# A change to a kernel

A Trainium2 kernel in raw Bass. Each change is traced through the code before it is run; then its result is given, and at the end why.

## The inputs

The reference program's inputs, by name, type and shape:

~~~text
L0_attn_x: float32 [8, 256, 128]
L0_attn_Wq: float32 [1024, 128]
L0_attn_Wk: float32 [1024, 128]
L0_attn_Wv: float32 [2048, 128]
L0_attn_Wb: float32 [16, 128]
L0_attn_Wa: float32 [16, 128]
L0_attn_A_log: float32 [16]
L0_attn_dt_bias: float32 [16]
L0_attn_Wo: float32 [128, 2048]
L0_attn_conv_q: float32 [1024, 4]
L0_attn_conv_k: float32 [1024, 4]
L0_attn_conv_v: float32 [2048, 4]
L0_ffn_weight: float32 [128, 128]
L1_attn_wq: float32 [128, 128]
L1_attn_wk: float32 [32, 128]
L1_attn_wv: float32 [32, 128]
L1_attn_wo: float32 [128, 128]
L1_ffn_Wr: float32 [8, 128]
L1_ffn_Wg: float32 [8, 512, 128]
L1_ffn_Wu: float32 [8, 512, 128]
L1_ffn_Wd: float32 [8, 128, 512]
~~~

## The kernel

This version passes the check below. Parts that the changes do not touch are left out, as marked.

~~~python
# ... lines 1 to 7 stand in the diff
ALU = mybir.AluOpType
ACT = mybir.ActivationFunctionType
AX = mybir.AxisListType
NB, T, D = 8, 256, 128
H, DK, DV = 16, 64, 128
NE, DFF = 8, 512
NP = NB // 2
NT = 16
GH = 2
NG = H // GH
NJ = GH * 4
NN = NP * NG
RK = 10
LAG = 9
# ... lines 22 to 28 left out
def program(nc, x_d, wqkv_d, conv_d, wab_d, gate_d, wo_d, sgn_d, lay2_d, wex_d,
            ident_d, bmask_d, emask_d, lmask_d, sel_d, reset_d, out_d):
    with ExitStack() as ctx:
        def sb(name, shape, dt=F32):
            return ctx.enter_context(nc.sbuf_tensor(name, shape, dt))
        def sem(name):
            return ctx.enter_context(nc.semaphore(name))
        D2 = [ctx.enter_context(nc.psum_tensor(f"pair{i}", [128, 1024], F32)) for i in range(2)]
        bank = [D2[i // 2][:, 512 * (i % 2):512 * (i % 2) + 512] for i in range(4)]
        bank += [ctx.enter_context(nc.psum_tensor(f"bank{i}", [128, 512], F32)) for i in range(4, 8)]
        X = sb("X", [128, NT, 128])
        ident = sb("ident", [128, 128])
        identb = sb("identb", [128, 128], BF16)
        emask = sb("emask", [128, 256])
        emaskb = sb("emaskb", [128, 2, 128], BF16)
# ... lines 44 to 46 left out
        cst = sb("cst", [128, 1])
        nh = sb("nh", [128, 8])
        conv = sb("conv", [128, 32, 4])
        WQ = sb("WQ", [128, 6144])
# ... lines 51 to 66 stand in the diff
        YP = sb("YP", [128, NJ, 64])
        XP = sb("XP", [128, NJ, 64])
# ... lines 69 to 75 left out
        ones = sb("ones", [128, 32])
        spare = sb("spare", [128, 2])
# ... lines 78 to 83 stand in the diff
        QN = sb("QN", [128, 2, 4, H])
        Vt = sb("V", [128, 4, GH, 4, 128])
        U = sb("U", [128, GH, 4, 128])
# ... lines 87 to 90 left out
        et = sb("et", [128, 2, 512])
        qb = sb("qb", [128, 2, 512])
        xT = sb("xnT", [128, 3, 512])
        xn = sb("xn", [128, 4, 128])
# ... lines 95 to 100 stand in the diff
        lay2 = kyf[:, 0:LAY2]
        awq, awk, awv, awo, wr = (kyf[:, o:o + k] for o, k in ((0, 128), (128, 32), (160, 32), (192, 128), (320, 8)))
# ... lines 103 to 106 left out
        QT = [a.bitcast(BF16).rearrange("p (x m t) -> p x m t", x=2, m=4) for a in (SM[:, 3072:5120], SM[:, 0:2048], WQ[:, 4096:6144])]
# ... lines 108 to 143 left out
        POS = [PPf[:, 280 + 16 * i:296 + 16 * i].bitcast(U32).rearrange("p (k t) -> p k t", k=2) for i in range(2)]
        IW = [PPf[:, 312 + NS * i:312 + NS * i + NS].bitcast(U32) for i in range(2)]
# ... lines 146 to 152 stand in the diff
            sem(f"s_n{n}") for n in ("st", "ag", "var", "rs", "xn", "tr", "xT"))
        s_kproj, s_kcopy, s_ktap, s_kconv, s_kfin, s_ksq, s_ksel = (
            sem(f"s_k{n}") for n in ("proj", "copy", "tap", "conv", "fin", "sq", "sel"))
# ... lines 156 to 164 stand in the diff
        s_u1p, s_u1, s_v2p, s_v2, s_u2p, s_u2 = (sem(f"s_{n}") for n in ("u1p", "u1", "v2p", "v2", "u2p", "u2"))
        s_o, s_osq, s_ot, s_ms, s_mt, s_r1, s_r2, s_wo, s_x = (
            sem(f"s_{n}") for n in ("o", "osq", "ot", "ms", "mt", "r1", "r2", "wo", "x"))
        s_sgn, s_sgp, s_sgx = sem("s_sgn"), sem("s_sgp"), sem("s_sgx")
        s_one = sem("s_one")
        s_pp, s_p1, s_py, s_p2, s_p3, s_vz = (sem(f"s_{n}") for n in ("pp", "p1", "py", "p2", "p3", "vz"))
        s_un, s_em = [sem("s_un0"), sem("s_un1")], [sem("s_em0"), sem("s_em1")]
        s_tp, s_cm, s_ct, s_cq, l_mx, s_sm, s_dc, s_eo, s_xa = (
            sem(n) for n in ("s_tp", "s_cm", "s_ct", "s_cq", "l_mx", "s_sm", "s_dc", "s_eo", "s_xa"))
        RD, RD4 = 34, 17
        s_rp, s_lg, s_rd, s_re, s_rk, s_rkd, s_ix2 = (sem(f"s_{n}") for n in ("rp", "lg", "rd", "re", "rk", "rkd", "ix2"))
        l_sc, l_xs, l_w, l_ys, l_g = (sem("l_sc0"), sem("l_sc1")), [sem(f"l_xs{k}") for k in range(NX)], [sem(f"l_w{k}") for k in range(6)], [
            sem(f"l_ys{k}") for k in range(3)], [sem(f"l_g{k}") for k in range(4)]
        s_et, s_xt, s_g, s_u, s_rg, s_h, s_y, s_ye, s_xo = (sem(f"s_{n}") for n in ("et", "xt", "g", "u", "rg", "h", "y", "ye", "xo"))
        def ct_of(t):
            return (1 - t % 2) * 8 + (t // 2) % 8
        def squares_of(t):
            return (et, vc)[t // 2 % 2][:, t % 2, :] if t < NK0 else kc[:, t % 2, :]
        def ky_of(t):
            return (ky, vy)[t // 2 % 2 if t < NK0 else 0][:, t % 2]
        def kc_of(t):
# ... lines 186 to 191 stand in the diff
            return bank[1 if hh and n < NN - 3 else 6]
        def wbank(n, hh):
# ... lines 194 to 196 left out
        def mask(lv, q):
            return lmask[q, lv:lv + 1, :].to_broadcast([q.stop - q.start, NJ, 64])
# ... lines 199 to 202 left out
        ALL = slice(0, 128)
# ... lines 204 to 206 left out
                  (("at", 0, 1), ("sg", 2, 2), ("at", 1, 1), ("at", 2, 2), ("sg", 3, 0), ("at", 3, 1), ("ex", 0, 0), ("ex", 1, 0),
                   ("ex", 2, 2), ("ex", 3, 1))]
# ... lines 209 to 216 stand in the diff
            if p < NP - 1:
                GAP[NG * p + 21] = ("norm", ("sg", p))
                GAP[NG * p + 22] = ("signed", p)
        GAP[35] = ("norm", ("at", 0))
        GAP[NN + LAG - 1] = ("norm", ("at", 1))
        def gap(s, kind):
            k, v = GAP[s] if s in GAP else (None, None)
# ... lines 224 to 258 left out
        for q, b, per in ((1, 2, 6), (2, 11, 3), (3, 27, 3)):
# ... lines 260 to 334 left out
        def emptied(item):
# ... lines 336 to 344 left out
            if kind == "signed":
                return s_sgx, NP
            return {"router": s_lg, "rank": s_rkd, "T": s_xt, "Y": s_ye, "G": s_rg, "U": s_h}[kind], item[1] + 1
        def free(item):
            k = bank_of(item)
            i = TURNS[k].index(item)
            if i:
# ... lines 352 to 358 stand in the diff
        @block.sync
        def _(e):
            e.dma_start(X[:, :, :], x_d.rearrange("b (c p) d -> p (b c) d", p=128)).then_inc(l_x, 16)
            e.dma_start(ident[:, :], ident_d).then_inc(l_id, 16)
# ... lines 363 to 369 left out
            e.dma_start(lmask[:, :, :], lmask_d[:, 4:6, :]).then_inc(l_mask, 16)
# ... lines 371 to 395 stand in the diff
                    e.dma_start(FB[64 * hh:64 * hh + 64, sl, :],
                                fscr[p % 2, GH * g + hh:GH * g + hh + 1, :].to_broadcast([64, 512])).then_inc(s_fb[sl], 16)
            def blocks(n):
                e.wait_ge(s_am, 6 * n + 6)
# ... lines 400 to 412 left out
            def clear():
                e.wait_ge(s_set, NS_SET - 1)
                z = idle[:, 0:256].bitcast(F32)
                for S in range(2):
                    e.dma_start(xs_d[S].rearrange("(i p) c -> p i c", p=128), z.unsqueeze(1).to_broadcast([128, NS, 128])).then_inc(l_zero, 16)
            def replicate(q, k):
# ... lines 419 to 428 stand in the diff
                        e.wait_ge(s_wo, 2 * NN)
# ... lines 430 to 438 left out
            def item(kind, *a):
# ... lines 440 to 447 left out
                elif kind == "load":
# ... lines 449 to 452 left out
                    else:
                        e.wait_ge(l_rep[3], 16 * len(REP))
                        e.wait_ge(s_p3, 2 * NP)
# ... lines 456 to 470 left out
                elif kind == "out":
# ... lines 472 to 494 stand in the diff
                if n >= NN - 3:
# ... lines 496 to 501 left out
        def _(e):
            def norm(key, b, sm, value):
# ... lines 504 to 507 left out
                if i:
                    e.wait_ge(s_nxT, i)
# ... lines 510 to 513 left out
            def gap_wait(s):
# ... lines 515 to 518 left out
                if key is not None:
                    e.wait_ge(s_nxT, NI[key] + 1)
                p = gap(s, "signed")
                if p is not None:
# ... lines 523 to 537 stand in the diff
                if t % 16 == 0:
                    e.wait_ge(s_nxT, NI["l0", p] + 1)
                if t >= NK0:
                    if t % 2:
                        e.wait_ge(s_vtap, 2 * g + 2)
                    else:
                        e.wait_ge(s_am, 6 * g + 5)
                elif t >= 2:
                    e.wait_ge(s_ktap, t - 1)
# ... lines 547 to 549 left out
            def ksel(t):
# ... lines 551 to 556 left out
                ins.then_inc(s_ksel, 1)
            def gates(p):
                if p:
                    e.wait_ge(s_vV, 2 * (NG * p + 2 - LAG) - 1)
# ... lines 561 to 563 left out
            def vproj(v):
# ... lines 565 to 571 stand in the diff
                    else:
                        e.wait_ge(s_ktap, NK0)
                        gap_wait(LAG)
                e.matmul(vbank(v)[:, :], wqkv[:, ct * 128:(ct + 1) * 128], xT[:, (n // NG) % 3, :],
                         start=True, stop=True).then_inc(s_vproj, 1)
            def vtr(v):
                n, hh = v // 2, v % 2
                if hh:
                    e.wait_ge(s_vV, v)
                    if n + 1 < NN:
                        gap_wait(n + 1 + LAG)
                else:
                    e.wait_ge(s_vtap, v + 1)
                e.wait_ge(s_vfin, v + 1)
                for k in range(4):
                    ins = e.transpose(bank[0][:, k * 128:(k + 1) * 128], vc[:, hh, k * 128:(k + 1) * 128], ident[:, :])
# ... lines 588 to 620 stand in the diff
                    e.wait_ge(s_kfin, 2 * n + 2)
                    e.wait_ge(s_kt, n + 1)
                    e.wait_ge(s_ktap, min(2 * (n + LAG) + 2, 2 * NN))
# ... lines 624 to 627 left out
                if n or i:
                    e.wait_ge(s_am, 6 * n + 2 * i)
# ... lines 630 to 636 left out
                ins.then_inc(s_gk, 1)
# ... lines 638 to 745 left out
            def signed_mm(p, b, sm, value):
# ... lines 747 to 749 left out
                e.wait_ge(s_nxT, NI["sg", p] + 1)
# ... lines 751 to 757 left out
            for t in range(NK0):
# ... lines 759 to 767 left out
                if t == 2:
                    e.wait_ge(s_set, NS_SET - 1)
                    for o in (0, 32, 64):
                        e.matmul(bank[7][o:o + 32, :], identb[:, 0:32], idle[:, :], start=True, stop=True)
                    e.matmul(bank[4][:, :], identb[:, :], idle[:, :], start=True, stop=True)
                if t >= 2:
# ... lines 774 to 781 stand in the diff
                e.wait_ge(*free((kind, q)))
                if kind == "Q":
                    e.wait_ge(l_aw, 16)
                    e.wait_ge(s_nxT, NI["at", q] + 1)
# ... lines 786 to 792 left out
            def unit(ch, q, r):
                f, d, t0 = r % 6, D2[ch], 256 * ch
                if r == 0 and q == 0:
                    e.wait_ge(s_am, 6 * NN)
                    if ch == 0:
                        e.wait_ge(s_vV, 2 * NN)
                        e.wait_ge(s_x, 8 * (NN - 3))
                    else:
                        e.wait_ge(s_exp, 3 * NN)
                        e.wait_ge(s_vtap, 2 * NN)
# ... lines 803 to 840 left out
            def values(kind, ch, q, c):
# ... lines 842 to 851 left out
                for t in range(c + 1):
                    for m in range(4):
                        for g in range(4):
                            a = 3 * (g // 2) + EXPU.index((c, t))
                            ins = e.matmul(bank[5][32 * g:32 * g + 32, o:o + 128],
# ... lines 857 to 859 left out
                                           skip_group_check=True)
# ... lines 861 to 874 left out
            def rank(S):
# ... lines 876 to 879 left out
                for t in range(8):
                    ins = e.matmul(b[:, t + 1:9, :], every, Ab[:, t:t + 1, :].to_broadcast([128, 8 - t, 8]), start=False, stop=t == 7,
                                   skip_group_check=True)
# ... lines 883 to 931 left out
            for s in range(LAG, NN + LAG + 3):
# ... lines 933 to 946 stand in the diff
                if gap(s, "lengths") is not None: lengths(gap(s, "lengths"))
                if gap(s, "gates") is not None: gates(s // NG)
                if gap(s, "norm") is not None: norm(gap(s, "norm"), bank[0], s_vV, 2 * g - 1)
                if gap(s, "signed") is not None: signed_mm(gap(s, "signed"), bank[0], s_vV, 2 * g - 1)
# ... lines 951 to 957 stand in the diff
                elif j < 0: fill(2)
                more(s, 4)
                if has_g: vproj(2 * g)
                if has_j: inv_d(j)
                elif j < 0: fill(2)
                if has_g: vproj(2 * g + 1)
                if has_k and s % NG == NG - 1: ksel(2 * s)
# ... lines 965 to 996 left out
        def _(e):
# ... lines 998 to 1019 left out
            def ksq(t):
                e.wait_ge(s_kfin, t + 1)
                if 4 <= t < NK0:
                    e.wait_ge(s_ksel, t - 3)
                e.activation(squares_of(t).rearrange("p (b t) -> p b t", b=2), KQ[:, (t // 2) % RK, :, t % 2, :], ACT.Square).then_inc(s_ksq, 1)
            def vcopy(v):
# ... lines 1026 to 1028 left out
                else:
                    e.wait_ge(s_kfin, NK0)
                e.activation(vy[:, v % 2, :, 3:259], vbank(v)[:, :].rearrange("p (b t) -> p b t", b=2), ACT.Copy).then_inc(s_vcopy, 1)
                if v >= 2:
                    e.wait_ge(s_vtr, v - 1)
                else:
                    e.wait_ge(s_ksel, NK0)
                e.activation(vc[:, v % 2, :], vbank(v)[:, :], ACT.Copy, scale=conv[:, 16 + v % 16, 3:4]).then_inc(s_vtap, 1)
# ... lines 1037 to 1041 left out
            def vV(v):
# ... lines 1043 to 1046 left out
                e.activation(Vt[:, n % 4, hh, :, :], bank[0][:, :].rearrange("p (t n) -> p t n", t=4), ACT.Copy).then_inc(s_vV, 1)
            def gates1(p):
                a = 6 * p
                e.wait_ge(s_gd, 7 * p + 2)
                e.activation(gE, gB, ACT.Abs).then_inc(s_ga, 1)
                e.activation(gl, gx, ACT.Abs).then_inc(s_ga, 1)
                e.wait_ge(s_ga, a + 1)
                e.activation(gE, gE, ACT.Exp, scale=-1.0).then_inc(s_ga, 1)
                e.wait_ge(s_ga, a + 2)
                e.activation(gl, gl, ACT.Exp, scale=-1.0).then_inc(s_ga, 1)
# ... lines 1057 to 1063 stand in the diff
                e.wait_ge(s_gn, p + 1)
# ... lines 1065 to 1087 stand in the diff
                    e.wait_ge(s_u2p, n)
                e.activation(YF[0:64, :, 0:64], YP[0:64], ACT.Copy).then_inc(s_yfc, 1)
                e.activation(YF[64:128, :, 64:128], YP[64:128], ACT.Copy).then_inc(s_yfc, 1)
            def inv_n(n):
                e.wait_ge(s_ic, n + 1)
                e.activation(PP[64:128], wide(bank[4])[64:128], ACT.Copy, scale=-1.0).then_inc(s_in, 1)
            def inv_o(n):
# ... lines 1095 to 1097 left out
                e.activation(YF[0:64, :, 64:128], wide(bank[5])[0:64], ACT.Copy).then_inc(s_yfo, 1)
            def u1(n):
# ... lines 1100 to 1102 left out
                e.activation(U[:, :, 0:4:2, :], bank[6][:, :].rearrange("p (h b n) -> p h b n", h=GH, b=2), ACT.Copy).then_inc(s_u1, 1)
            def u2(n):
                e.wait_ge(s_u2p, n + 1)
                e.activation(U[:, :, 1:4:2, :], bank[6][:, :].rearrange("p (h b n) -> p h b n", h=GH, b=2), ACT.Copy).then_inc(s_u2, 1)
            def ot(n, hh):
# ... lines 1108 to 1111 left out
                e.activation(OT(n)[:, hh, :], obank(n, hh)[:, :], ACT.Copy).then_inc(s_ot, 1)
# ... lines 1113 to 1115 left out
            for t in range(NK0):
                kcopy(t)
                if t == 2:
                    e.wait_ge(l_gate, 16)
                    e.activation(gate[:, 4:5], gate[:, 0:1], ACT.Exp).then_inc(s_gexp, 1)
                if t == NK0 - 1:
                    lengths2(0)
                if t:
# ... lines 1124 to 1131 stand in the diff
                if t == 13:
                    norm(("l0", 1))
                if t == NK0 - 2:
                    lengths1(0)
            ksilu(NK0 - 1)
            ksq(NK0 - 2)
            ksq(NK0 - 1)
# ... lines 1139 to 1145 stand in the diff
                    e.wait_ge(s_pp, 3 * q + 1)
                    if q:
                        e.wait_ge(l_rep[q - 1], 16 * len(REP))
                    else:
                        e.wait_ge(s_ksel, 2 * NN)
                    e.activation(Q1, bank[bank_of((kind, q))][:, :], ACT.Copy).then_inc(s_p1, 1)
                elif kind == "QQ":
                    q, = a
                    e.wait_ge(s_py, 2 * q + 1)
                    e.activation(Q2, Qy, ACT.Copy).then_inc(s_p2, 1)
                elif kind == "K":
                    q, = a
                    e.wait_ge(s_pp, 3 * q + 2)
                    if q == 0:
                        e.wait_ge(s_gk, 3 * 25)
                    elif q == 1:
                        e.wait_ge(s_vconv, 6 * NN)
                    e.activation(K1[q], bank[bank_of((kind, q))][0:32, :], ACT.Copy).then_inc(s_p1, 1)
                elif kind == "KK":
                    q, = a
                    e.wait_ge(s_py, 2 * q + 2)
                    e.activation(K2, Ky[q], ACT.Copy).then_inc(s_p2, 1)
# ... lines 1168 to 1196 left out
                elif kind == "T":
# ... lines 1198 to 1201 left out
                    e.activation(XST[i % 2], bank[7][:, 0:128], ACT.Copy).then_inc(s_xt, 1)
# ... lines 1203 to 1208 left out
                elif kind == "Y":
# ... lines 1210 to 1213 left out
                    e.activation(YB[i % 3], bank[7][:, 0:128], ACT.Copy).then_inc(s_ye, 1)
# ... lines 1215 to 1218 left out
            for s in range(LAG, NN + LAG + 3):
                g, i, j, w = s - LAG, s - LAG - 1, s - LAG - 2, s - LAG - 3
                has_k, has_g, has_i, has_j, has_w = LAG < s < NN, 0 <= g < NN, 0 <= i < NN, 0 <= j < NN, w >= 0
                has_p = LAG <= s < NN - 1
                has_l, p = s % NG == 0 and LAG < s <= NN, s // NG - 1
                has_e = s % NG == NG - 1 and LAG < s < NN
                if has_g: exp(g, 0)
                if 0 <= j - 1 < NN - 3: ot(j - 1, 0)
                if g == NN: vV(2 * g - 1)
                if has_l: lengths2(p)
                if has_g: exp(g, 1)
# ... lines 1230 to 1236 stand in the diff
                if has_k: ksilu(2 * s)
# ... lines 1238 to 1273 left out
        def _(e):
# ... lines 1275 to 1319 left out
            def kconv(t, taps=range(3)):
                if 0 in taps:
                    e.wait_ge(s_kcopy, t + 1)
                    e.wait_ge(s_ktap, t + 1)
                for k in taps:
                    tap(k2(t), ky_of(t), ct_of(t), s_kconv, t, k)
            def vconv(v):
                e.wait_ge(s_vcopy, v + 1)
                e.wait_ge(s_vtap, v + 1)
                for k in range(3):
# ... lines 1330 to 1337 stand in the diff
            def gates2(p, k):
                d = 7 * p
                if k == 0:
                    e.wait_ge(s_ga, 6 * p + 6)
# ... lines 1342 to 1345 left out
                elif k == 2:
                    e.scalar_tensor_tensor(gE, gB, 0.0, gE, ALU.min, ALU.subtract).then_inc(s_gd, 1)
# ... lines 1348 to 1350 left out
                else:
                    e.wait_ge(s_gd, d + 6)
                    e.tensor_scalar(gc[32:48, :], gE, 0.6931471805599453, None, ALU.add).then_inc(s_gd, 1)
            def lengths1(p):
# ... lines 1355 to 1375 stand in the diff
                AM = AMt[:, n % 3]
                if i == 0 and n >= 3:
                    e.wait_ge(s_o, 2 * (n - 3) + 2)
# ... lines 1379 to 1385 stand in the diff
                else:
                    ins = e.tensor_tensor(AM[:, hh, :, 256:512].rearrange("p b (k t) -> p b k t", k=2),
                                          G[:, :].rearrange("p (b k t) -> p b k t", b=2, k=2),
                                          E.rearrange("p (b t) -> p b t", b=2).unsqueeze(2).to_broadcast([128, 2, 2, 128]), ALU.mult)
                ins.then_inc(s_am, 1)
# ... lines 1391 to 1407 left out
            def inv_y(n, lv):
# ... lines 1409 to 1411 left out
                e.tensor_tensor(y, y, odd(bank[5][:, :]), ALU.subtract).then_inc(s_iy, 1)
# ... lines 1413 to 1423 left out
            def rms(n):
# ... lines 1425 to 1429 left out
                e.scalar_tensor_tensor(RR[:, 0, :, :], ST[:, :, 0].rearrange("p (h t) -> p t h", h=GH), 1.0 / 128,
                                       QN[:, n // NG % 2, :, GH * (n % NG):GH * (n % NG) + GH], ALU.mult, ALU.add).then_inc(s_r1, 1)
# ... lines 1432 to 1446 left out
            e.memset(cst[:, 0:1], 1.0).then_inc(s_set, 1)
# ... lines 1448 to 1454 left out
            e.tensor_copy(identb[:, :], ident[:, :]).then_inc(s_set, 1)
            norm2(("l0", 0))
            e.memset(idle[:, :], 0.0).then_inc(s_set, 1)
            e.memset(ones[:, :], 1.0).then_inc(s_set, 1)
# ... lines 1459 to 1474 stand in the diff
                    gates1(0)
# ... lines 1476 to 1479 left out
                if t == 10:
                    e.wait_ge(s_set, NS_SET)
                    e.wait_ge(l_mask, 64)
                    for k in range(5):
# ... lines 1484 to 1489 stand in the diff
                my = MY[ch].rearrange("p (a m) -> p a m", m=4)
# ... lines 1491 to 1494 left out
                e.scalar_tensor_tensor(my, mx, -1.0, part(0), ALU.mult, ALU.subtract).then_inc(s_tp, 1)
# ... lines 1496 to 1498 left out
                e.tensor_tensor(part(2), my, part(1), ALU.subtract).then_inc(s_cm, 1)
            def route(S, k):
# ... lines 1501 to 1519 left out
                elif k == 2:
                    e.wait_ge(s_rd, then(e.tensor_tensor(EQ, EQ, first.unsqueeze(1).to_broadcast([128, 8, 8]), ALU.mult)))
# ... lines 1522 to 1630 left out
            for s in range(LAG, NN + LAG + 3):
                g, i, j, w = s - LAG, s - LAG - 1, s - LAG - 2, s - LAG - 3
                has_k, has_g, has_i, has_j, has_w = LAG < s < NN, 0 <= g < NN, 0 <= i < NN, 0 <= j < NN, w >= 0
                has_p = LAG <= s < NN - 1
                has_l, p = s % NG == 0 and LAG < s <= NN, s // NG - 1
                has_e = s % NG == NG - 1 and LAG < s < NN
                has_n = s % NG == NG - 1 and s + 1 < NN
                if has_k: kconv(2 * s)
                for it in PREP0.get(s - 1, []):
                    if it[0] != "V": item(*it)
                if has_l: lengths2(p)
                if has_j: inv_p(j, 1)
                if has_g: am(g, 0)
# ... lines 1644 to 1656 stand in the diff
                if has_k: kconv(2 * s + 1, [1])
                if has_j: inv_y(j, 1)
                more(s, 3)
                if has_k: kconv(2 * s + 1, [2])
                if has_g: am(g, 4)
                if has_g: am(g, 5)
# ... lines 1663 to 1685 left out
        def _(e):
# ... lines 1687 to 1695 left out
            norm(("l0", 0))
# ... lines 1697 to 1708 stand in the diff
                if n:
                    e.wait_ge(s_su, c)
                e.memset(diag, -1.0).then_inc(s_su, 1)
                for k in range(14, 0, -1):
                    c += 1
                    e.wait_ge(s_su, c)
                    e.tensor_tensor(tmp[:, :, 0:k, 0:15 - k], sub[:, :, 0:k, k:k + 1].to_broadcast([128, 2, k, 15 - k]),
                                    sub[:, :, k:k + 1, k + 1:16].to_broadcast([128, 2, k, 15 - k]), ALU.mult).then_inc(s_su, 1)
                    c += 1
                    e.wait_ge(s_su, c)
                    e.tensor_tensor(sub[:, :, 0:k, k + 1:16], sub[:, :, 0:k, k + 1:16], tmp[:, :, 0:k, 0:15 - k],
                                    ALU.subtract).then_inc(s_su, 1)
            def scaled(n):
                e.wait_ge(s_fb[n % 2], 32 * (n // 2) + 32)
                e.wait_ge(s_kfin, 2 * n + 2)
                if n >= 2:
# ... lines 1725 to 1730 stand in the diff
                    e.wait_ge(s_p2, 2 * q + 1)
                    if q:
                        e.wait_ge(l_rep[q - 1], 16 * len(REP))
                    e.tensor_tensor(Q3, Qy, Q2, ALU.subtract).then_inc(s_p3, 1)
                elif kind == "KK":
# ... lines 1736 to 1739 left out
                    e.tensor_tensor(K3, Ky[q], K2, ALU.subtract).then_inc(s_p3, 1)
# ... lines 1741 to 1750 left out
                elif kind == "res":
# ... lines 1752 to 1757 left out
                    for k in range(2):
                        e.indirect_dma_start(GB[t % 4][k], None, ys_d[S], bass.IndirectOffsetOnAxis(ap=POS[S][:, k, t % 8:t % 8 + 1], axis=0)).then_inc(
# ... lines 1760 to 1765 stand in the diff
                if w >= 0:
# ... lines 1767 to 1770 left out
                if s == 34:
                    e.wait_ge(s_gd, 7 * NP)
                    e.wait_ge(s_gk, 3 * 24)
# ... lines 1774 to 1777 left out
                if g == NN:
                    e.wait_ge(s_gk, 3 * NN)
                    e.wait_ge(s_vconv, 6 * NN)
                    e.wait_ge(s_vtap, 2 * NN)
                    e.memset(SM[:, 2048:3072].bitcast(BF16), 1.0)
# ... lines 1783 to 1786 left out
                        ins = e.memset(ONESM[:, m, 8 * m:8 * m + 8], 1.0)
# ... lines 1788 to 1793 stand in the diff
                        for it in tick(t):
# ... lines 1795 to 1873 left out
~~~

## The check

Each version is built for the chip and then run in the instruction-level simulator with its race detector on. The run must end, and the outputs must be finite and agree with the reference within bounds. A version can fail by a data race, a semaphore race, a deadlock, NaN or inf, wrong values, a read of memory that it has not written, or a refusal by the build. The simulator fills memory that was never written with NaN and refuses most reads of bytes that still belong to an earlier tile. The race detector takes semaphore waits and drains, with what follows from them, as order. Queue order serves between TensorE's matmuls and transposes, except in the row-tile case below; on another engine it does not order a compute instruction's write after an earlier compute instruction's read, whatever the distance. It also counts as data races, when nothing orders them, two engines on one PSUM bank and 32-partition quadrant, reads included; two matmuls from different row tiles of one tiling mode into one bank and quadrant; and two Pool instructions in which different Q7 cores both read or both write the same 16 partitions, the cores being counted from each operand's start partition. A wait on an engine's compute instruction covers its earlier compute instructions. Most reads of SBUF or PSUM bytes last written under another tensor's name are refused, padding included.

## Change 1, to the kernel above

~~~diff
--- before.py
+++ after.py
@@ -1,7 +1,6 @@
 import concourse.bass as bass
 from concourse import mybir
 from contextlib import ExitStack
-import struct
 F32 = mybir.dt.float32
 BF16 = mybir.dt.bfloat16
 U32 = mybir.dt.uint32
@@ -51,16 +50,14 @@
         wqkv = WQ[:, 0:4096]
         wo = WQ[:, 4096:6144].rearrange("p (h d) -> p h d", h=H)
         SM = sb("SM", [128, 6406])
-        gB, gE = SM[32:48, 0:512], SM[32:48, 512:1024]
+        gB, gE = SM[96:112, 3072:3584], SM[96:112, 3584:4096]
         gx, gl, gc, gn, reset = (SM[0:80, o:o + 512] for o in (3072, 3584, 4096, 4608, 5120))
-        spl = SM[0:80, 5632:6400].bitcast(BF16).rearrange("p (k t) -> p k t", k=3)
         gate = SM[0:80, 6400:6406]
-        fr = SM[32:48, 0:512]
-        nq = SM[64:80, 0:512]
+        fr = SM[96:112, 4096:4608]
+        nq = SM[96:112, 4608:5120]
+        CB = SM[:, 6144:6272].rearrange("p (x t h) -> p x t h", x=2, t=4)
         FB = SM[:, 2048:3072].rearrange("p (s t) -> p s t", s=2)
         KT2 = SM[:, 1024:2048].rearrange("p (s b t) -> p s b t", s=2, b=2)
-        CRt = [SM[o:o + 6, 0:512].bitcast(BF16).rearrange("p (h t) -> p h t", h=GH) for o in (0, 96)]
-        DRt = [SM[o:o + 6, 512:1024].bitcast(BF16).rearrange("p (h t) -> p h t", h=GH) for o in (0, 96)]
         KQ = sb("KQ", [128, RK, 2, 2, 256])
         AMt = sb("AM", [128, 3, GH, 2, 768])
         YF = sb("YF", [128, NJ, 128])
@@ -78,6 +75,7 @@
         ST = sb("ST", [128, 8, 32])
         scratch = nc.dram_tensor("scratch", (4, 12, 32, 32), F32, kind="Internal").ap()
         fscr = nc.dram_tensor("fscr", (2, H, 512), F32, kind="Internal").ap()
+        dscr = nc.dram_tensor("dscr", (2, H, 512), F32, kind="Internal").ap()
         xs_d = [nc.dram_tensor(f"xs{i}", (NS * 128, 128), F32, kind="Internal").ap() for i in range(2)]
         ys_d = [nc.dram_tensor(f"ys{i}", (NS * 128, 128), F32, kind="Internal").ap() for i in range(2)]
         PP = sb("PP", [128, NJ, 64])
@@ -95,6 +93,7 @@
         st = sb("st", [128, 2, 40])
         RR = sb("RR", [128, 2, 4, GH])
         sgn = sb("sgn", [128, 128])
+        ER = [SM[:, 0:512], SM[:, 512:1024], SM[:, 5632:6144], et[:, 0, :], et[:, 1, :]]
         KQf, AMf, Vf = flat(KQ[:, :, :, :, :]), flat(AMt[:, :, :, :, :]), flat(Vt[:, :, :, :, :])
         YFf, kyf, vyf, etf, qbf = flat(YF[:, :, :]), flat(ky[:, :, :, :]), flat(vy[:, :, :, :]), flat(et[:, :, :]), flat(qb[:, :, :])
         Uf, kcf, vcf = flat(U[:, :, :, :]), flat(kc[:, :, :]), flat(vc[:, :, :])
@@ -146,7 +145,6 @@
         (l_x, l_id, l_wq, l_cv, l_wab, l_gate, l_mask, l_wo) = (
             sem(f"l_{n}") for n in ("x", "id", "wq", "cv", "wab", "gate", "mask", "wo"))
         l_aw, l_zero, l_rep = sem("l_aw"), sem("l_zero"), [sem(f"l_rep{q}") for q in range(NP)]
-        s_rows = [sem("s_rows0"), sem("s_rows1")]
         s_out = sem("s_out")
         s_set, s_zero, s_gexp = sem("s_set"), sem("s_zero"), sem("s_gexp")
         s_nst, s_nag, s_nvar, s_nrs, s_nxn, s_ntr, s_nxT = (
@@ -156,9 +154,9 @@
         s_vproj, s_vcopy, s_vtap, s_vconv, s_vfin, s_vtr, s_vV = (
             sem(f"s_v{n}") for n in ("proj", "copy", "tap", "conv", "fin", "tr", "V"))
         s_gab, s_gd, s_ga, s_gn, s_gl, s_gs = (sem(f"s_g{n}") for n in ("ab", "d", "a", "n", "l", "s"))
-        s_ge, s_gk, s_exp, s_am = (sem(f"s_{n}") for n in ("ge", "gk", "exp", "am"))
+        s_mk, s_gk, s_exp, s_am = (sem(f"s_{n}") for n in ("mk", "gk", "exp", "am"))
         s_fr, s_fw, s_kt, s_nq, s_qp, s_qn = (sem(f"s_{n}") for n in ("fr", "fw", "kt", "nq", "qp", "qn"))
-        s_fb = [sem("s_fb0"), sem("s_fb1")]
+        s_fb, s_fd = [sem("s_fb0"), sem("s_fb1")], [sem(f"s_fd{i}") for i in range(3)]
         s_bi, s_su, s_tt, s_i0, s_iy, s_ix, s_ia, s_ip, s_ib, s_ic, s_in, s_id, s_yfd, s_yfo, s_yfc = (
             sem(f"s_{n}") for n in ("bi", "su", "tt", "i0", "iy", "ix", "ia", "ip", "ib", "ic", "in", "id", "yfd", "yfo", "yfc"))
         s_bo = [sem(f"s_bo{a}") for a in range(4)]
@@ -186,6 +184,8 @@
             return (kc, qb)[t // 2 % 2 if t < NK0 else 0][:, t % 2, :]
         def kbank(t):
             return bank[t % 2 if t < NK0 else 3 - t % 2]
+        def lengths_bank(p):
+            return bank[0 if p else 5]
         def vbank(v):
             return bank[2 * (v % 2)]
         def obank(n, hh):
@@ -209,8 +209,8 @@
         NI = {(a, i): k for k, (a, i, _, _, _) in enumerate(NORMS)}
         GAP = {}
         for p in range(NP):
-            GAP[NG * p + LAG] = ("lengths", p)
             if p:
+                GAP[NG * p + NG] = ("lengths", p)
                 GAP[NG * p + 2] = ("gates", p)
             if 1 <= p < NP - 1:
                 GAP[NG * p + 7] = ("norm", ("l0", p + 1))
@@ -352,7 +352,6 @@
                 return emptied(TURNS[k][i - 1])
             return {0: (s_em[0], 12 * NP), 4: (s_x, 8 * NN), 6: (s_r1, NN), 7: (s_nq, NP)}[k]
         NS_SET = 8
-        ONES = struct.unpack("f", struct.pack("I", 0x3F803F80))[0]
         NSU = 29
         NK0 = 2 * LAG + 2
         block = ctx.enter_context(nc.Block())
@@ -371,25 +370,39 @@
             e.dma_start(reset, reset_d).then_inc(l_mask, 16)
             e.dma_start(wo, wo_d).then_inc(l_wo, 16)
             e.dma_start(sgn[:, :], sgn_d).then_inc(l_wo, 16)
-            e.wait_ge(s_zero, 5)
-            def rows(n):
-                p, g, sl = n // NG, n % NG, n % 2
-                src, dst = slice(g * GH, g * GH + GH), slice(64 + g * GH, 64 + g * GH + GH)
-                e.wait_ge(s_gs, 3 * p + 3)
-                if n >= 2:
-                    e.wait_ge(s_ge, 3 * (n - 2) + 3)
-                for r in range(3):
-                    e.dma_start(CRt[sl][r:r + 1, :, :], spl[src, r, :]).then_inc(s_rows[sl], 16)
-                    e.dma_start(DRt[sl][3 + r:4 + r, :, :], spl[dst, r, :]).then_inc(s_rows[sl], 16)
+            e.wait_ge(s_zero, 3)
             def factors(p):
-                e.wait_ge(s_fr, p + 1)
+                e.wait_ge(s_gs, p + 1)
                 if p >= 2:
                     e.wait_ge(s_kt, NG * (p - 1))
+                    e.wait_ge(s_mk, 3 * NG * (p - 1))
+                e.dma_start(dscr[p % 2], gn[64:80, :]).then_inc(s_fw, 16)
+                e.wait_ge(s_fr, p + 1)
                 e.dma_start(fscr[p % 2], fr).then_inc(s_fw, 16)
+            def exponents(n):
+                p, h = n // NG, GH * (n % NG)
+                if n % NG == 0:
+                    e.wait_ge(s_fw, 32 * p + 32)
+                d = dscr[p % 2, h:h + GH, :]
+                for i in range(3):
+                    q = 3 * n + i
+                    if q >= 5:
+                        e.wait_ge(s_am, 2 * (q - 4))
+                    elif q >= 3:
+                        e.wait_ge(s_ksel, NK0)
+                    if n:
+                        e.wait_ge(s_mk, 3 * (n - 1) + i + 1)
+                    if i < 2:
+                        rows = d[:, 256 * i:256 * i + 256]
+                    else:
+                        rows = d.rearrange("h (b t) -> (h b) t", b=2)[:, 128:256]
+                    w = 256 if i < 2 else 128
+                    e.dma_start(ER[q % 5].rearrange("p (x t) -> p x t", t=w),
+                                rows.unsqueeze(0).to_broadcast([128, 512 // w, w])).then_inc(s_fd[i], 16)
             def spread(n):
                 p, g, sl = n // NG, n % NG, n % 2
                 if g == 0:
-                    e.wait_ge(s_fw, 16 * p + 16)
+                    e.wait_ge(s_fw, 32 * p + 32)
                 if n >= 2:
                     e.wait_ge(s_kt, n - 1)
                 for hh in range(GH):
@@ -419,10 +432,11 @@
                 side, jj, gp = REP[k]
                 if k == 0:
                     if q == 0:
-                        e.wait_ge(s_gs, 3 * NP)
+                        e.wait_ge(s_fw, 32 * NP)
+                        e.wait_ge(s_qp, NP)
                         e.wait_ge(s_one, 1)
                     elif q == 1:
-                        e.wait_ge(s_ge, 3 * NN)
+                        e.wait_ge(s_am, 6 * NN)
                         e.wait_ge(s_gk, 3 * NN)
                         e.wait_ge(s_one, 3)
                     elif q == 2:
@@ -472,23 +486,14 @@
                     t, = a
                     e.wait_ge(s_xo, 2 * t + 2)
                     e.dma_start(out_d[t // 2, (t % 2) * 128:(t % 2) * 128 + 128, :], X[:, t, :]).then_inc(s_out, 16)
-            def rows_first():
-                for r in range(3):
-                    if r < 2:
-                        e.wait_ge(s_gl, 2 + r)
-                    else:
-                        e.wait_ge(s_gs, 3)
-                    e.dma_start(CRt[0][r:r + 1, :, :], spl[0:GH, r, :]).then_inc(s_rows[0], 16)
-                    e.dma_start(DRt[0][3 + r:4 + r, :, :], spl[64:64 + GH, r, :]).then_inc(s_rows[0], 16)
             factors(0)
-            rows_first()
+            exponents(0)
             spread(0)
-            rows(1)
             spread(1)
             for n in range(NN):
                 if n and n + 1 < NN: spread(n + 1)
+                if n + 1 < NN: exponents(n + 1)
                 blocks(n)
-                if 0 < n < NN - 1: rows(n + 1)
                 if n % NG == NG - 2 and n + 2 < NN: factors((n + 2) // NG)
                 if n == 2: clear()
                 if n == 24: weights()
@@ -523,15 +528,19 @@
                     e.wait_ge(s_sgx, p + 1)
                 p = gap(s, "lengths")
                 if p is not None:
-                    e.wait_ge(s_qn, p + 1)
+                    e.wait_ge(s_qn, 2 * p + 2)
             def lengths(p):
                 e.wait_ge(s_nq, p + 1)
+                e.wait_ge(s_gs, p + 1)
                 if p:
-                    e.wait_ge(s_vV, 2 * NG * p - 1)
+                    e.wait_ge(s_vV, 2 * (NG * p + NG - LAG) - 1)
                 else:
-                    e.wait_ge(s_ktap, NK0)
+                    e.wait_ge(s_nxT, 2)
+                b = lengths_bank(p)
                 for k in range(4):
-                    ins = e.matmul(bank[0][:, k * 16:k * 16 + 16], nq[:, k * 128:(k + 1) * 128], ident[64:80, 64:80], start=True, stop=True)
+                    e.matmul(b[:, k * 16:k * 16 + 16], nq[:, k * 128:(k + 1) * 128], ident[96:112, 96:112], start=True, stop=True)
+                for k in range(4):
+                    ins = e.matmul(b[:, 64 + k * 16:64 + k * 16 + 16], gn[0:16, k * 128:(k + 1) * 128], ident[0:16, 0:16], start=True, stop=True)
                 ins.then_inc(s_qp, 1)
             def kproj(t):
                 p, g = t // 16, t // 2 - LAG - 1
@@ -565,7 +574,9 @@
                 n, hh = v // 2, v % 2
                 ct = 16 + v % 16
                 if hh:
-                    e.wait_ge(s_exp, 3 * n + 3)
+                    e.wait_ge(s_ktap, min(2 * (n + LAG) + 2, 2 * NN))
+                    if n:
+                        e.wait_ge(s_vtap, v - 1)
                 else:
                     if n:
                         e.wait_ge(s_vV, v)
@@ -588,33 +599,6 @@
                 ins.then_inc(s_vtr, 1)
             def spans(i):
                 return [(i, 0, 0, 512)] if i < 2 else [(0, 128, 0, 256), (1, 128, 256, 256)]
-            def decay(n, i):
-                q, sl = 3 * n + i, n % 2
-                CR, DR = CRt[sl], DRt[sl]
-                if i == 0:
-                    e.wait_ge(s_rows[sl], 96 * (n // 2 + 1))
-                if q:
-                    e.wait_ge(s_exp, q)
-                if i == 0 and n:
-                    e.wait_ge(s_vtap, 2 * n)
-                    e.wait_ge(s_ktap, min(2 * (n + LAG) + 2, 2 * NN))
-                if i < 2:
-                    e3 = bank[2][:, :].rearrange("p (h t) -> p h t", h=GH)
-                    for hh in range(GH):
-                        e.matmul(e3[:, hh, :], CR[0:6, hh, i * 256:i * 256 + 128], DR[0:6, hh, i * 256:i * 256 + 256],
-                                 start=hh == 0, stop=False, skip_group_check=True)
-                    ins = e.matmul(e3[:, :, 0:128], identb[:, :], emaskb[:, 1:2, :].to_broadcast([128, GH, 128]), start=False, stop=True,
-                                   skip_group_check=True)
-                else:
-                    e4 = bank[2][:, :].rearrange("p (h b t) -> p h b t", h=GH, b=2)
-                    for hh in range(GH):
-                        for b in range(2):
-                            o = b * 256 + 128
-                            e.matmul(e4[:, hh, b, :], CR[0:6, hh, o:o + 128], DR[0:6, hh, o:o + 128],
-                                     start=hh + b == 0, stop=False, skip_group_check=True)
-                    ins = e.matmul(e4, identb[:, :], emaskb[:, 1:2, :].unsqueeze(1).to_broadcast([128, GH, 2, 128]), start=False, stop=True,
-                                   skip_group_check=True)
-                ins.then_inc(s_ge, 1)
             def gram(n, i):
                 m = n % RK
                 if i == 0:
@@ -774,8 +758,9 @@
                     fill(2)
             for t in range(NK0 - 4, NK0):
                 ksel(t)
+            lengths(0)
             e.wait_ge(l_wo, 32)
-            e.wait_ge(s_zero, 5)
+            e.wait_ge(s_zero, 3)
             def prep(kind, q):
                 b = bank[bank_of((kind, q))]
                 x = NORMS[NI["at", q]][4]
@@ -933,14 +918,12 @@
                 g, i, j, w = s - LAG, s - LAG - 1, s - LAG - 2, s - LAG - 3
                 has_k, has_g, has_i, has_j, has_w = LAG < s < NN, 0 <= g < NN, 0 <= i < NN, 0 <= j < NN, w >= 0
                 has_p = LAG <= s < NN - 1
-                if has_g: decay(g, 0)
                 if g == NN: vtr(2 * g - 1)
                 more(s, 0)
                 if has_j: inv_a(j, 1)
                 elif j < 0: fill(2)
                 more(s, 1)
                 if has_g: gram(g, 0)
-                if has_g: decay(g, 1)
                 if has_w: squares(w)
                 more(s, 2)
                 if has_g: gram(g, 1)
@@ -951,7 +934,6 @@
                 if has_j: inv_b(j, 1)
                 elif j < 0: fill(4)
                 more(s, 3)
-                if has_g: decay(g, 2)
                 if has_g: gram(g, 2)
                 if 0 < g < NN: vtr(2 * g - 1)
                 if has_j: inv_c(j)
@@ -1057,7 +1039,7 @@
             def gates2(p):
                 a = 6 * p
                 e.wait_ge(s_ga, a + 3)
-                e.activation(gE, gE, ACT.Ln, bias=cst[32:48, 0:1]).then_inc(s_ga, 1)
+                e.activation(gE, gE, ACT.Ln, bias=cst[96:112, 0:1]).then_inc(s_ga, 1)
                 e.wait_ge(s_ga, a + 4)
                 e.activation(gl, gl, ACT.Ln, bias=cst[0:80, 0:1]).then_inc(s_ga, 1)
             def lengths1(p):
@@ -1065,23 +1047,24 @@
                 e.activation(gn, gn, ACT.Ln).then_inc(s_gl, 1)
             def lengths2(p):
                 if p:
-                    e.wait_ge(s_rows[0], 96 * 4 * p)
-                    e.wait_ge(s_rows[1], 96 * 4 * p)
-                    e.wait_ge(s_fw, 16 * p)
-                e.wait_ge(s_gs, 3 * p + 1)
+                    e.wait_ge(s_fw, 32 * p)
+                e.wait_ge(s_gs, p + 1)
                 e.activation(fr, gn[32:48, :], ACT.Exp).then_inc(s_fr, 1)
-                e.activation(spl[:, 0, :], gn, ACT.Copy).then_inc(s_gl, 1)
-            def lengths3(p):
-                e.wait_ge(s_gs, 3 * p + 2)
-                e.activation(spl[:, 1, :], gn, ACT.Copy).then_inc(s_gl, 1)
             def exp(n, i):
-                q = 3 * n + i
-                e.wait_ge(s_ge, q + 1)
-                if q >= 2:
-                    e.wait_ge(s_am, 2 * q - 2)
-                else:
-                    e.wait_ge(s_ksel, NK0)
-                e.activation(et[:, q % 2, :], bank[2][:, :], ACT.Exp).then_inc(s_exp, 1)
+                p, h = n // NG, GH * (n % NG)
+                E = ER[(3 * n + i) % 5]
+                if i == 0:
+                    e.wait_ge(s_qn, 2 * p + 2)
+                e.wait_ge(s_mk, 3 * n + i + 1)
+                for hh in range(GH):
+                    if i < 2:
+                        a = E[:, 256 * hh:256 * hh + 256]
+                        ins = e.activation(a, a, ACT.Exp, bias=CB[:, p % 2, 2 * i, h + hh:h + hh + 1])
+                    else:
+                        for b in range(2):
+                            a = E[:, 256 * hh + 128 * b:256 * hh + 128 * b + 128]
+                            ins = e.activation(a, a, ACT.Exp, bias=CB[:, p % 2, 2 * b + 1, h + hh:h + hh + 1])
+                ins.then_inc(s_exp, 1)
             def inv_yf(n):
                 e.wait_ge(s_iy, 2 * n + 2)
                 if n:
@@ -1124,8 +1107,6 @@
                     ksilu(t - 1)
                 if t >= 2:
                     ksq(t - 2)
-                if t == NK0 - 1:
-                    lengths3(0)
                 if t == 5:
                     gates1(0)
                     gates2(0)
@@ -1139,7 +1120,7 @@
             exp_ahead()
             e.wait_ge(l_wo, 32)
             e.activation(sgn[:, :], sgn[:, :], ACT.Sign).then_inc(s_sgn, 1)
-            e.wait_ge(s_zero, 5)
+            e.wait_ge(s_zero, 3)
             def item(kind, *a):
                 if kind == "Q":
                     q, = a
@@ -1230,7 +1211,6 @@
                 more(s, 0)
                 more(s, 1)
                 if gap(s, "norm") is not None: norm(gap(s, "norm"))
-                if has_l: lengths3(p)
                 more(s, 2)
                 if has_g: exp(g, 2)
                 more(s, 3)
@@ -1330,8 +1310,6 @@
                     tap(v2(v), vy[:, v % 2], 16 + v % 16, s_vconv, v, k)
             def gates1(p):
                 e.wait_ge(s_gab, 2 * p + 2)
-                if p:
-                    e.wait_ge(s_fw, 16 * p)
                 b = bank[0 if p else 2]
                 e.tensor_scalar(gx, b[0:80, :], gate[:, 1:2], None, ALU.add).then_inc(s_gd, 1)
                 e.tensor_copy(gB, b[96:112, :]).then_inc(s_gd, 1)
@@ -1355,21 +1333,18 @@
                 e.wait_ge(s_ksel, 16 * p + 16)
                 if p:
                     e.wait_ge(s_qp, p)
+                    e.wait_ge(s_fw, 32 * p)
                 e.tensor_scalar(nq, bank[7][64:80, :], 1e-12, 1e-6, ALU.max, ALU.mult).then_inc(s_nq, 1)
                 e.tensor_scalar(gn, bank[7][0:80, :], 1e-12, None, ALU.max).then_inc(s_gn, 1)
             def lengths(p):
                 e.wait_ge(s_qp, p + 1)
-                e.tensor_copy(QN[:, p % 2], bank[0][:, 0:64].rearrange("p (t h) -> p t h", t=4)).then_inc(s_qn, 1)
+                b = lengths_bank(p)
+                e.tensor_copy(QN[:, p % 2], b[:, 0:64].rearrange("p (t h) -> p t h", t=4)).then_inc(s_qn, 1)
+                e.tensor_copy(CB[:, p % 2], b[:, 64:128].rearrange("p (t h) -> p t h", t=4)).then_inc(s_qn, 1)
             def lengths2(p):
-                e.wait_ge(s_gl, 3 * p + 1)
+                e.wait_ge(s_gl, p + 1)
                 e.wait_ge(s_gd, 7 * p + 7)
                 e.scalar_tensor_tensor(gn, gn, gate[:, 3:4], gc, ALU.mult, ALU.add).then_inc(s_gs, 1)
-            def lengths3(p):
-                e.wait_ge(s_gl, 3 * p + 2)
-                e.tensor_tensor(gn, gn, spl[:, 0, :], ALU.subtract).then_inc(s_gs, 1)
-            def lengths4(p):
-                e.wait_ge(s_gl, 3 * p + 3)
-                e.tensor_tensor(spl[:, 2, :], gn, spl[:, 1, :], ALU.subtract).then_inc(s_gs, 1)
             def am(n, i):
                 part, hh = i // 2, i % 2
                 q = 3 * n + part
@@ -1379,7 +1354,7 @@
                 e.wait_ge(s_exp, q + 1)
                 e.wait_ge(s_gk, q + 1)
                 G = bank[(3, 1)[hh]]
-                E = et[:, q % 2, 256 * hh:256 * hh + 256]
+                E = ER[q % 5][:, 256 * hh:256 * hh + 256]
                 if part < 2:
                     ins = e.tensor_tensor(AM[:, hh, part, :].rearrange("p (c n) -> p c n", c=3)[:, 0:3:2, :],
                                           G[:, :].rearrange("p (k t) -> p k t", k=2), E.unsqueeze(1).to_broadcast([128, 2, 256]), ALU.mult)
@@ -1459,16 +1434,9 @@
             e.wait_ge(l_cv, 16)
             e.wait_ge(s_set, NS_SET - 1)
             for t in range(NK0):
-                if t < NK0 - 1:
-                    kconv(t)
-                else:
-                    kconv(t, [0])
-                    lengths3(0)
-                    kconv(t, [1, 2])
+                kconv(t)
                 if t == NK0 - 2:
                     lengths2(0)
-                if t == NK0 - 1:
-                    lengths4(0)
                 if t == 3:
                     e.wait_ge(s_gexp, 1)
                     e.tensor_scalar(gate[:, 5:6], gate[:, 4:5], gate[:, 2:3], None, ALU.mult).then_inc(s_set, 1)
@@ -1484,6 +1452,7 @@
                         gates2(0, k)
                 if t == NK0 - 3:
                     lengths1(0)
+            lengths(0)
             def top(ch, q, x):
                 part = lambda k: MXP[ch][x].rearrange("p c (g k m) -> p (c g) k m", g=2, k=3)[:, :, k, :]
                 mx = MX[ch][:, x].rearrange("p c g m -> p (c g) m")
@@ -1644,13 +1613,11 @@
                 if has_g: am(g, 1)
                 more(s, 0)
                 more(s, 1)
-                if has_l: lengths3(p)
                 if has_k: kconv(2 * s + 1, [0])
                 if has_w: rms(w)
                 more(s, 2)
                 if has_g: am(g, 2)
                 if has_g: am(g, 3)
-                if has_l: lengths4(p)
                 if gap(s, "gates") is not None: gates1(s // NG)
                 if gap(s, "lengths") is not None: lengths(gap(s, "lengths"))
                 if gap(s, "signed") is not None: signed(gap(s, "signed"), bank[0])
@@ -1697,12 +1664,9 @@
             e.wait_ge(s_set, NS_SET - 1)
             e.wait_ge(l_mask, 64)
             e.tensor_copy(emaskb[:, :, :], emask[:, :].rearrange("p (k t) -> p k t", k=2)).then_inc(s_zero, 1)
-            e.memset(SM[0:6, 0:1024], ONES).then_inc(s_zero, 1)
             e.memset(YF[:, :, :], 0.0).then_inc(s_zero, 1)
             e.memset(SU[:, :], 0.0).then_inc(s_zero, 1)
-            e.wait_ge(s_zero, 4)
-            e.memset(SM[96:102, 0:1024], ONES).then_inc(s_zero, 1)
-            e.wait_ge(s_zero, 5)
+            e.wait_ge(s_zero, 3)
             def substitute(n):
                 c = NSU * n
                 e.wait_ge(s_bi, 64 * n + 64)
@@ -1725,6 +1689,12 @@
                     e.wait_ge(s_gk, 3 * (n - 2) + 3)
                 e.tensor_tensor(KT2[:, n % 2], KQ[:, n % RK, :, 0, :], FB[:, n % 2, :].rearrange("p (b t) -> p b t", b=2),
                                 ALU.mult).then_inc(s_kt, 1)
+            def causal(n):
+                for i in range(3):
+                    x, w = (2, 256) if i < 2 else (4, 128)
+                    a = ER[(3 * n + i) % 5].rearrange("p (x t) -> p x t", t=w)[:, :, 0:128]
+                    e.wait_ge(s_fd[i], 16 * n + 16)
+                    e.affine_select(a, a, [[0, x], [1, 128]], ALU.is_ge, -1e30, 0, -1).then_inc(s_mk, 1)
             def item(kind, *a):
                 if kind == "QQ":
                     q, = a
@@ -1760,6 +1730,7 @@
                             l_g[t % 4], 16)
             norm(("l0", 1))
             scaled(0)
+            causal(0)
             for s in range(LAG, NN + LAG + 3):
                 g, w = s - LAG, s - LAG - 3
                 if g + 1 < NN: scaled(g + 1)
@@ -1788,6 +1759,7 @@
                     ins.then_inc(s_one, 1)
                 if gap(s + 1, "norm") is not None:
                     norm(gap(s + 1, "norm"))
+                if g + 1 < NN: causal(g + 1)
                 if g < NN: substitute(g)
                 for k in range(10):
                     for t in MORE.get((s, k), []):
~~~

### Trace

1. Hunks in order.
- `struct` import goes.
- `gB`, `gE`, `fr`, `nq` move to `SM[96:112]`, columns 3072:5120. `CB` is new at `SM[:, 6144:6272]`. `spl`, `CRt`, `DRt` go.
- DRAM `dscr` (2, 16, 512) is new.
- `ER`: five [128, 512] slots, three in `SM`, two in `et`.
- `s_rows`, `s_ge` go. `s_mk`, `s_fd[0..2]` are new.
- `lengths_bank`: bank 5 for p=0, else bank 0. GAP "lengths" moves to 8p+8 for p≥1.
- Sync: `rows` goes, `factors` also stores `gn[64:80]`, `exponents` is new, `s_fw` counts 32 per p, `replicate` waits change.
- TensorE: `lengths` gets eight matmuls, `vproj` waits change, `decay` goes, `lengths(0)` moves to the prologue.
- ScalarE: Ln bias `cst[96:112]`, `lengths3` goes, `exp` works in place on `ER` with bias `CB`.
- VectorE: the `s_fw` wait moves from `gates1` to `lengths1`, `lengths` copies `CB`, `lengths3/4` go, `am` reads `ER`.
- Pool: two memsets go (`s_zero` 3), `causal` is new.

2. Do the new `SM` regions overlap live ones? `gB`, `gE`, `fr`, `nq` share columns with `gx..gn`, but those sit on partitions 0:80. `reset` ends at column 5632, `ER[2]` is 5632:6144, `CB` 6144:6272, `gate` starts at 6400. `KT2` and `FB` hold 1024:3072. The regions are disjoint.

3. GAP keys. New keys are 16, 24, 32. Gates use 10, 18, 26, norm l0 15, 23, sg 21/22, 29/30, 37/38, then 35 and 40. No key is overwritten.

4. Are the moved VectorE operands legal? `gates2` k=2 reads `gB` and `gE`, both from partition 96. The last arm, `tensor_scalar(gc[32:48, :], gE, ...)`, has a single input. The arms in lines 1342–1345 and 1348–1350 are left out, so their operands cannot be checked.

5. `s_fw`. `factors(p)` adds 16 twice, and every printed wait is a multiple of 32. Can increments of `factors(p+1)` meet a wait meant for p? It is issued at n=8p+6 behind `s_gs ≥ p+2`. That follows VectorE `lengths1(p+1)`, which waits `s_fw ≥ 32(p+1)`. The two sets are never in flight together, and the same wait protects `gn` from being rewritten under the `dscr` store.

6. `fr` and `gates1`. The wait `s_fw ≥ 16p` existed because `gB` aliased `fr`. They now lie at 3072 and 4096. ScalarE `lengths2(p)` still waits `s_fw ≥ 32p` before it rewrites `fr`. Nothing is lost with the removed wait.

7. `ER` ring, q=3n+i. For q=0..2 the slots are `SM` bytes with no earlier printed user now. For q=3,4 the slots are `et`, used by `squares_of`. The DMA waits `s_ksel ≥ 20`, and TensorE emits `ksel(16..19)` at the prologue's end. For q≥5 the last reader of slot q−5 is `am`, count 2(q−5)+2 = 2(q−4), which matches: q=5 needs 2, q=50 needs 92, q=95 needs 182 ≤ 192. `s_fd[i]` is reused only after `s_mk ≥ 3(n−1)+i+1`, so each semaphore has one DMA in flight. The chain DMA → `s_fd` → `causal` → `s_mk` → `exp` → `s_exp` → `am` is complete.

8. Does that chain deadlock? `exponents(n+1)` needs `s_am` up to 2(3n+5−4) = 6n+2, reached by `am(n,1)`. Pool at step g runs `causal(g+1)` before `substitute(g)`, and sync issues `exponents(g+1)` before `blocks(g)`, so the orders agree. At n+1=8, `factors(1)` was issued at n=6, and its `s_gs ≥ 2` comes at s=16 before `am(7,·)`. `exp(8,0)` at s=17 needs `s_qn ≥ 4`, produced at s=16. No cycle shows.

9. `CB` and `gn` reuse. `CB[:, p%2]` is written by VectorE `lengths(p)`, and `exp` waits `s_qn ≥ 2p+2` first. The rewrite for p=2 at s=24 follows TensorE's `s_vV ≥ 29`, a ScalarE instruction later than `exp(7,·)`. VectorE rewrites `gn` only after `s_qp ≥ p`.

10. Is bank 2 still ordered without `decay`? `vproj` with hh=1 writes `vbank` = bank 2. It waits `s_ktap ≥ min(2(n+9)+2, 64)`, which for n from 1 to 22 covers the even k tile (bank 3) and the odd one (bank 2) of step s=n+9. `s_vtap ≥ v−1` covers the reads of v−2. `kproj` for odd t keeps `s_vtap ≥ 2g+2`. Both directions are closed by those waits.

11. The new matmuls in TensorE `lengths(p)`. The first four have stationary `nq[:, ...]` at partitions 96:112 and moving `ident[96:112, 96:112]`, K=16, output `b[:, 0:64]`. The next four have `gn[0:16, ...]` and `ident[0:16, 0:16]`, K=16, output `b[:, 64:128]`. The Trainium skill, TensorE: Matmul & The Clock Gate, states that the row tile comes from the operands' start partition, at 0/32/64/96. Both groups are therefore legal, with row tile 96 for the first and row tile 0 for the second. Both have K=16 and M=128, so the tiling mode is the same.

12. Do the two groups meet in one bank and quadrant? Both write bank 5 at p=0, all 128 partitions, so all four quadrants, in disjoint columns. The Trainium skill, PSUM — Partial Sum Buffer, states that different row tiles must not access one bank at once, that software has to synchronise them, and that a different address in the bank still collides. Between the two `for k in range(4)` loops there is no `wait_ge`, and the first four carry no `then_inc`. Only the eighth matmul increments `s_qp`. The waits on `s_nq`, `s_gs` and `s_nxT` all precede the first matmul. The check does not accept queue order across row tiles of one tiling mode in one bank and quadrant. The old code used the single tile at partition 64, so this pair is new. The fourth and fifth matmuls are unordered on every schedule.

13. Remaining places. `affine_select` runs in place on SBUF from partition 0, so each Q7 core keeps its own 16 partitions. The Trainium skill does not say what operand limits that instruction has. The `exp` biases are [128,1] fp32 columns, and h+hh ≤ 15. The `exponents` DMAs have runs of 256 or 128 contiguous floats: i<2 gives [128, 2, 256] and i=2 gives [128, 4, 128]. The prologue's dummy matmuls name banks 7 and 4. Other prologue users of bank 5 would be in lines left out. `s_zero` now totals 3, matching all waits.

14. Weighing. The row-tile conflict in `lengths(0)` is certain and is met at the end of the TensorE prologue, before `exp(0,0)` can run, since that needs `s_qn ≥ 2`. It recurs in bank 0 at s=16, 24, 32. A build refusal is possible only through unseen `gates2` arms or the new Pool instruction, and no printed line shows one. Value errors would appear later. The forecast is a data race between the row-tile-96 and row-tile-0 matmuls in bank 5.

Verdict before the run: it fails with a data race (chance of passing: 6 in 100).

### Result

The version failed with a data race.

~~~text
PsumBankConflict: PSUM bank conflict (core 0): PE WRITE(bank5) and the earlier PE WRITE(bank5) both use PSUM bank 5, partitions 0-31, and nothing orders them: the earlier instruction is PE instruction #104 and engine PE is only synchronized with PE instructions through #92. PSUM collision: two Tensor Engine matmuls from different row tiles (stationary operands at SBUF partitions 96 and 0, tiling mode 32x128) write the same PSUM bank quadrant (partitions 0-127 and 0-127) without ordering. The PE array runs different row tiles of one tiling mode concurrently; on trn2 this is NRT error 1004 (PSUM_COLLISION) at 4 or more fp32 columns per matmul and silently wrong sums at 1-2 columns.
Prior Instruction I-2091 :  PE Matmult out=[dt.float32@bank5_set+48:[[512, 128], [1, 16]]] in=[dt.float32@ident_set+12384:[[128, 16], [1, 16]], dt.float32@SM_set+619968:[[6406, 16], [1, 128]]] start_tensor_calc=True stop_tensor_calc=True tile_size=(32, 128) tile_position=(96, 0) 
Current Instruction I-2092 :  PE Matmult out=[dt.float32@bank5_set+64:[[512, 128], [1, 16]]] in=[dt.float32@ident_set:[[128, 16], [1, 16]], dt.float32@SM_set+4608:[[6406, 16], [1, 128]]] start_tensor_calc=True stop_tensor_calc=True tile_size=(32, 128) tile_position=(0, 0) 
~~~

## Trying a fix

Step 12 found it: I-2091 is the fourth `nq` matmul, row tile 96, and I-2092 the first `gn[0:16]` one, row tile 0, both in bank 5, with PE synchronized only through #92. Counting both groups on `s_qp` orders them, in bank 0 too.

~~~diff
--- before.py
+++ after.py
@@ -434,5 +434,5 @@
                     if q == 0:
                         e.wait_ge(s_fw, 32 * NP)
-                        e.wait_ge(s_qp, NP)
+                        e.wait_ge(s_qp, 2 * NP)
                         e.wait_ge(s_one, 1)
                     elif q == 1:
@@ -539,5 +539,7 @@
                 b = lengths_bank(p)
                 for k in range(4):
-                    e.matmul(b[:, k * 16:k * 16 + 16], nq[:, k * 128:(k + 1) * 128], ident[96:112, 96:112], start=True, stop=True)
+                    ins = e.matmul(b[:, k * 16:k * 16 + 16], nq[:, k * 128:(k + 1) * 128], ident[96:112, 96:112], start=True, stop=True)
+                ins.then_inc(s_qp, 1)
+                e.wait_ge(s_qp, 2 * p + 1)
                 for k in range(4):
                     ins = e.matmul(b[:, 64 + k * 16:64 + k * 16 + 16], gn[0:16, k * 128:(k + 1) * 128], ident[0:16, 0:16], start=True, stop=True)
@@ -1333,10 +1335,10 @@
                 e.wait_ge(s_ksel, 16 * p + 16)
                 if p:
-                    e.wait_ge(s_qp, p)
+                    e.wait_ge(s_qp, 2 * p)
                     e.wait_ge(s_fw, 32 * p)
                 e.tensor_scalar(nq, bank[7][64:80, :], 1e-12, 1e-6, ALU.max, ALU.mult).then_inc(s_nq, 1)
                 e.tensor_scalar(gn, bank[7][0:80, :], 1e-12, None, ALU.max).then_inc(s_gn, 1)
             def lengths(p):
-                e.wait_ge(s_qp, p + 1)
+                e.wait_ge(s_qp, 2 * p + 2)
                 b = lengths_bank(p)
                 e.tensor_copy(QN[:, p % 2], b[:, 0:64].rearrange("p (t h) -> p t h", t=4)).then_inc(s_qn, 1)
~~~

TensorE waits for its fourth matmul before the fifth, so the two row tiles never overlap, in bank 5 or bank 0. `s_qp` now rises by two per call, and its three printed waits are doubled; a left-out wait on it would pass early. No cycle arises, because the increment waited for precedes the wait on the same engine. No semaphore is added. Faults hidden in left-out users of bank 5 or in `gates2` remain the larger risk. Chance of passing: 77 in 100.

The patched version passed the check.

The run confirms that one increment after the fourth matmul and a wait before the fifth remove the conflict, with the doubled counts agreeing; the patched version was not run on a chip. The patch cures the fault and keeps the whole change. It gives up only the overlap of the two groups in each `lengths(p)`. The same lines mend bank 0 for p≥1, which no run tested alone. No other printed place needs mending.

## Why change 1 failed

The rule comes from the message and from the Trainium skill, PSUM — Partial Sum Buffer, which agree: different row tiles of one tiling mode may not write one bank and quadrant unsynchronised, even in disjoint columns. Before the change, `lengths` used only the tile at partition 64, so queue order sufficed.

A chip would be harmed too: that page gives the error from 4 fp32 columns per matmul, and these write 16 (not run on a chip).

The trace in hindsight. Step 12 decided it, on the row tiles from step 11; both hold. Steps 4 and 13 left open the `gates2` arms, other prologue users of bank 5 and the `affine_select` operands. The patched version keeps these and passed, which settles those doubts for the check only. The recurrence in bank 0 at s=16, 24, 32 follows from the code; it was run only with the wait in place. The runs showed no second fault.

To carry over. When a change adds matmuls into a PSUM bank and 32-partition quadrant that other matmuls also write, compare the start partitions of their operands. Different row tiles of one tiling mode must be ordered there, by a completion increment and a wait or by an explicit drain, even on disjoint columns; queue order is not enough.
